# A change to a kernel

A Trainium2 kernel in raw Bass. Each change is traced through the code before it is run; then its result is given, and at the end why.

## The reference

~~~python
import numpy as np
import jax
import jax.numpy as jnp
def _softmax(x, axis=-1):
    return jax.nn.softmax(x, axis=axis)
def _gelu(x):
    return jax.nn.gelu(x, approximate=True)
def _silu(x):
    return jax.nn.silu(x)
def _sigmoid(x):
    return jax.nn.sigmoid(x)
def _layernorm(x, axis=-1, eps=1e-05):
    m = jnp.mean(x, axis=axis, keepdims=True)
    v = jnp.var(x, axis=axis, keepdims=True)
    return (x - m) / jnp.sqrt(v + eps)
def _scatter_add(tgt, idx, src, axis=0):
    return tgt.at[idx].add(src)
def _segment_sum(src, seg, n):
    return jax.ops.segment_sum(src, seg, n)
kernel_name = 'mk_seq_preln_d1_jaxref_r8_99ad74'
def setup_inputs(seed: int=0):
    np.random.seed(seed)
    _w = jnp.asarray
    def _L0_attn_setup():
        import jax, jax.numpy as jnp
        import numpy as np
        import math
        HIDDEN = 512
        NUM_HEADS = 32
        HEAD_DIM = HIDDEN // NUM_HEADS
        SCALE = 1.0 / HEAD_DIM
        def _alibi_slopes(n_heads: int) -> np.ndarray:
            cp2 = 2 ** math.floor(math.log2(n_heads))
            base = 2 ** (-2 ** (-(math.log2(cp2) - 3)))
            slopes = base ** np.arange(1, cp2 + 1, dtype=np.float32)
            if cp2 != n_heads:
                extra_base = 2 ** (-2 ** (-(math.log2(2 * cp2) - 3)))
                n_rem = min(cp2, n_heads - cp2)
                extra = extra_base ** np.arange(1, 1 + 2 * n_rem, 2, dtype=np.float32)
                slopes = np.concatenate([slopes, extra])
            return slopes.astype(np.float32)
        key = jax.random.key(seed)
        k1, k2, k3, k4, k5 = jax.random.split(key, 5)
        B, S = (2, 256)
        return {'hidden_states': jax.random.normal(k1, (B, S, HIDDEN), dtype=jnp.float32), 'w_attn': jax.random.normal(k2, (HIDDEN, 3 * HIDDEN), dtype=jnp.float32) * 0.02, 'b_attn': jnp.zeros((3 * HIDDEN,), dtype=jnp.float32), 'w_proj': jax.random.normal(k3, (HIDDEN, HIDDEN), dtype=jnp.float32) * 0.02, 'b_proj': jnp.zeros((HIDDEN,), dtype=jnp.float32)}
    _L0_attn_in = _L0_attn_setup()
    def _L0_ffn_setup():
        import jax, jax.numpy as jnp
        import numpy as np
        HIDDEN = 512
        INTER = 1376
        key = jax.random.key(seed)
        k0, k1, k2, k3 = jax.random.split(key, 4)
        scale_h = 1.0 / np.sqrt(HIDDEN)
        scale_i = 1.0 / np.sqrt(INTER)
        return {'x': jax.random.normal(k0, (4, 32, HIDDEN), dtype=jnp.float32), 'w_gate': jax.random.normal(k1, (INTER, HIDDEN), dtype=jnp.float32) * scale_h, 'w_up': jax.random.normal(k2, (INTER, HIDDEN), dtype=jnp.float32) * scale_h, 'w_down': jax.random.normal(k3, (HIDDEN, INTER), dtype=jnp.float32) * scale_i}
    _L0_ffn_in = _L0_ffn_setup()
    _d = {'L0_attn_hidden_states': _L0_attn_in['hidden_states'], 'L0_attn_w_attn': _L0_attn_in['w_attn'], 'L0_attn_b_attn': _L0_attn_in['b_attn'], 'L0_attn_w_proj': _L0_attn_in['w_proj'], 'L0_attn_b_proj': _L0_attn_in['b_proj'], 'L0_ffn_w_gate': _L0_ffn_in['w_gate'], 'L0_ffn_w_up': _L0_ffn_in['w_up'], 'L0_ffn_w_down': _L0_ffn_in['w_down']}
    _x0 = _d['L0_attn_hidden_states']
    _d['L0_attn_hidden_states'] = jax.random.normal(jax.random.fold_in(jax.random.key(seed), 1), (4, 512, 512), dtype=_x0.dtype)
    del _x0
    return _d
def reference(L0_attn_hidden_states, L0_attn_w_attn, L0_attn_b_attn, L0_attn_w_proj, L0_attn_b_proj, L0_ffn_w_gate, L0_ffn_w_up, L0_ffn_w_down):
    def _L0_attn_ref(hidden_states, w_attn, b_attn, w_proj, b_proj):
        import jax, jax.numpy as jnp
        import numpy as np
        import math
        HIDDEN = 512
        NUM_HEADS = 32
        HEAD_DIM = HIDDEN // NUM_HEADS
        SCALE = 1.0 / HEAD_DIM
        def _alibi_slopes(n_heads: int) -> np.ndarray:
            cp2 = 2 ** math.floor(math.log2(n_heads))
            base = 2 ** (-2 ** (-(math.log2(cp2) - 3)))
            slopes = base ** np.arange(1, cp2 + 1, dtype=np.float32)
            if cp2 != n_heads:
                extra_base = 2 ** (-2 ** (-(math.log2(2 * cp2) - 3)))
                n_rem = min(cp2, n_heads - cp2)
                extra = extra_base ** np.arange(1, 1 + 2 * n_rem, 2, dtype=np.float32)
                slopes = np.concatenate([slopes, extra])
            return slopes.astype(np.float32)
        B, S, _ = hidden_states.shape
        H, D = (NUM_HEADS, HEAD_DIM)
        qkv = hidden_states @ w_attn + b_attn
        q, k, v = jnp.split(qkv, 3, axis=-1)
        q = q.reshape(B, S, H, D)
        k = k.reshape(B, S, H, D)
        v = v.reshape(B, S, H, D)
        scores = jnp.einsum('bqhd,bkhd->bhqk', q, k) * SCALE
        slopes = jnp.asarray(_alibi_slopes(H))
        pos = jnp.arange(S)
        rel = pos[None, :] - pos[:, None]
        bias = slopes[:, None, None] * rel[None, :, :]
        causal = rel <= 0
        scores = jnp.where(causal[None, None], scores + bias[None], -jnp.inf)
        attn = jax.nn.softmax(scores, axis=-1)
        out = jnp.einsum('bhqk,bkhd->bqhd', attn, v).reshape(B, S, HIDDEN)
        return out @ w_proj + b_proj
    def _L0_ffn_ref(x, w_gate, w_up, w_down):
        import jax, jax.numpy as jnp
        import numpy as np
        HIDDEN = 512
        INTER = 1376
        gate = jax.nn.silu(jnp.einsum('bsh,ih->bsi', x, w_gate))
        up = jnp.einsum('bsh,ih->bsi', x, w_up)
        return jnp.einsum('bsi,hi->bsh', gate * up, w_down)
    x = L0_attn_hidden_states
    x = x + _L0_attn_ref(_layernorm(x, axis=-1), L0_attn_w_attn, L0_attn_b_attn, L0_attn_w_proj, L0_attn_b_proj)
    x = x + _L0_ffn_ref(_layernorm(x, axis=-1), L0_ffn_w_gate, L0_ffn_w_up, L0_ffn_w_down)
    return x
_drawn_inputs = setup_inputs
def setup_inputs(seed=0):
    import zlib
    import numpy as np
    out = dict(_drawn_inputs(seed))
    spreads = {'L0_attn_b_attn': (0.0, 0.1), 'L0_attn_b_proj': (0.0, 0.1)}
    factors = {}
    for name, (base, spread) in spreads.items():
        noise = np.random.default_rng([zlib.crc32(name.encode()), seed]).standard_normal(out[name].shape)
        drawn = base * np.exp(spread * noise) if base else spread * noise
        out[name] = jnp.asarray(drawn.astype(out[name].dtype))
    for name, factor in factors.items():
        out[name] = (out[name] * factor).astype(out[name].dtype)
    return out
~~~

## The kernel

This version passes the check below. Parts that the changes do not touch are left out, as marked.

~~~python
from contextlib import ExitStack
import numpy as np
import concourse.bass as bass
from concourse import mybir
F32 = mybir.dt.float32
F32R = mybir.dt.float32r
BF16 = mybir.dt.bfloat16
ACT = mybir.ActivationFunctionType
ALU = mybir.AluOpType
AX = mybir.AxisListType
P = 128
B, S, D = 4, 512, 512
H, HD = 32, 16
F = 1376
KT = D // P
TT = S // P
HG = P // HD
G = H // HG
NQ = H // 4
QG = NQ // G
SLOTS = 4
FT = (F + P - 1) // P
EPS = 1e-5
NEG = -1e30
Q_TERM = (0, 1, 2, 0, 1, 0)
K_TERM = (0, 0, 0, 1, 1, 2)
TERMS = len(Q_TERM)
ROW_X = TERMS * HD
K_MAX = ROW_X + 1
K_EXP = ROW_X + 5
T_TILES, S_TILES = ((0,), (1, 3), (2,)), ((3,), (2,), (0, 1))
WIDE = (512, 512, 256)
COL0 = (0, 512, 1024)
NBLK = sum(WIDE) // P
BM_AT, BM_N = (12, 8, 3), (4, 3, 3)
PT_RING = 6
TILES = ([("V", 0), ("V", 1), ("Q", 1), ("K", 1), ("V", 2), ("M", 0), ("V", 3), ("M", 1), ("Q", 2), ("K", 2)]
# ... lines 38 to 42 left out
TILE_BANK = [BANKS[kind][i] for kind, i in TILES]
BY_ACT = "TQKV"
BY_DVE = "TQKMP"
def act_reads(n):
    return sum(kind in BY_ACT for kind, _ in TILES[:n + 1])
def dve_reads(n):
    return sum(kind in BY_DVE for kind, _ in TILES[:n + 1])
# ... lines 50 to 55 left out
def made_in(b, g):
    return (b - 1, G - 1) if g == 0 else (b, g - 1)
# ... lines 58 to 60 left out
def slopes():
    start = 2.0 ** (-(2.0 ** -(np.log2(H) - 3)))
    return (start ** np.arange(1, H + 1, dtype=np.float32)).astype(np.float32)
def bf16_part(x):
    return (x.view(np.uint32) & np.uint32(0xFFFF0000)).view(np.float32)
def extra_rows():
    s, parts = slopes() * np.float32(HD), []
    for _ in range(3):
        p = bf16_part(s)
        parts.append(np.repeat(p[:, None], S, 1))
        s = s - p
    pos = np.arange(S, dtype=np.float32) - S // 2
    one = np.ones(S, np.float32)
    return np.concatenate(parts), np.stack([pos, one, pos, one, pos])
def rounds(b, per, k=0):
    return (b + 1) * per + k
def wait_apart(eng, apart, semaphore, value):
    eng.wait_ge(semaphore, value)
    eng.sem_inc(apart, 1)
def statistics(dve, src, stats, t):
    return dve.bn_stats(stats[:, t, :], src[:, t, :])
def moments(dve, stats, mv, moments_ready):
    for t in range(TT):
        last = dve.bn_aggr(mv[:, t, :], stats[:, t, :])
    last.then_inc(moments_ready, 1)
def normalise(dve, src, dst, mv, rstd, moments_ready, rstd_ready, count):
    dve.wait_ge(moments_ready, count)
    dve.wait_ge(rstd_ready, count)
    for t in range(TT):
        last = dve.tensor_scalar(dst[:, t, :], src[:, t, :], mv[:, t, 0:1], rstd[:, t:t + 1], ALU.subtract, ALU.mult)
    return last
def inverse_deviation(pool, apart, mv, rstd, minus_half, moments_ready, var_ready, rstd_ready, count):
    wait_apart(pool, apart, moments_ready, count)
    pool.tensor_scalar(mv[:, :, 1], mv[:, :, 1], EPS, None, ALU.add).then_inc(var_ready, 1)
    pool.wait_ge(var_ready, count)
    pool.tensor_tensor(rstd[:, :], mv[:, :, 1], minus_half[:, :], ALU.pow).then_inc(rstd_ready, 1)
def kernel_body(nc, x_d, wqkv_d, bqkv_d, wproj_d, bproj_d, wgu_d, wd_d, qx_d, kx_d, out_d):
    with ExitStack() as whole:
        bank = [whole.enter_context(nc.psum_tensor(f"bank{i}", [P, 512], F32)) for i in range(8)]
        ident = whole.enter_context(nc.sbuf_tensor("ident", [P, P], F32))
        minus_half = whole.enter_context(nc.sbuf_tensor("minus_half", [P, TT], F32))
        fT_hi = whole.enter_context(nc.sbuf_tensor("fT_hi", [P, KT, S], F32R))
        fT_lo = whole.enter_context(nc.sbuf_tensor("fT_lo", [P, KT, S], F32R))
# ... lines 104 to 106 left out
        tokens_dram = nc.dram_tensor("tokens_dram", [2 * B, TT, P, D], F32, kind="Internal").ap()
        attention(nc, x_d, wqkv_d, bqkv_d, wproj_d, bproj_d, qx_d, kx_d, tokens_dram, bank, ident, minus_half, fT_hi, fT_lo,
                  wgu_d, wgu_first, first_in, x1_stored)
        ffn(nc, tokens_dram, wgu_d, wd_d, out_d, bank, ident, minus_half, fT_hi, fT_lo, wgu_first, first_in,
            x1_stored)
def attention(nc, x_d, wqkv_d, bqkv_d, wproj_d, bproj_d, qx_d, kx_d, tokens_dram, bank, ident, minus_half, fT_hi, fT_lo,
              wgu_d, wgu_first, first_in, x1_stored):
    x_v = x_d.rearrange("b (t p) d -> b t p d", p=P)
    stack_dram = nc.dram_tensor("stack_dram", [2, G, TERMS, P, S], BF16, kind="Internal").ap()
    slopes_dram = nc.dram_tensor("slopes_dram", [3, H, S], BF16, kind="Internal").ap()
    k_rows_dram = nc.dram_tensor("k_rows_dram", [K_EXP - ROW_X, S], BF16, kind="Internal").ap()
    inv_dram = nc.dram_tensor("inv_dram", [COMPACT, HG, S], F32, kind="Internal").ap()
    pv_dram = nc.dram_tensor("pv_dram", [G, QG * P, S], F32, kind="Internal").ap()
    with ExitStack() as ctx:
        def sb(name, shape, dt=F32):
            return ctx.enter_context(nc.sbuf_tensor(name, shape, dt))
        def sem(name):
            return ctx.enter_context(nc.semaphore(name))
        wqkv_hi = sb("wqkv_hi", [P, KT, 3 * D], F32R)
        wqkv_lo = sb("wqkv_lo", [P, KT, 3 * D], F32R)
        wproj_hi = sb("wproj_hi", [P, KT, D], F32R)
        wproj_lo = sb("wproj_lo", [P, KT, D], F32R)
        bias_qkv = sb("bias_qkv", [P, 3 * G])
# ... lines 130 to 136 stand in the diff
        rstd = sb("rstd", [P, TT])
        aT_hi = sb("aT_hi", [P, G, S], F32R)
        aT_lo = sb("aT_lo", [P, G, S], F32R)
        part = sb("part", [P, 2, 3, S], BF16)
        rest = sb("rest", [P, S])
        q_st = sb("q_st", [P, SLOTS, 4, S], BF16)
        k_st = sb("k_st", [P, SLOTS, 4, S], BF16)
        pt = sb("pt", [P, PT_RING, NBLK * P])
        v_nat = sb("v_nat", [P, TT, H, 2 * HD])
# ... lines 146 to 149 left out
        weighed = sb("weighed", [P, 4, S])
# ... lines 151 to 154 left out
        xr = pt[:, XR_SLOTS[0]:XR_SLOTS[-1] + 1, :].rearrange("p a b -> p (a b)")[:, 0:TT * D].rearrange("p (t d) -> p t d", t=TT)
        pt_flat, n = pt[:, :, :].rearrange("p a b -> p (a b)"), KT * 3 * D
        wqkv_raw = pt_flat[:, 0:n].rearrange("p (k n) -> p k n", k=KT)
        wproj_raw = weighed
        row_sums = sb("row_sums", [P, HG * S // P])
        qx_raw = pt_flat[0:3 * H, n:n + S]
        kx_raw = pt_flat[ROW_X:K_EXP, n + S:n + 2 * S]
        qx_sb = q_st[0:3 * H, SLOTS - 1, 0, :]
        kx_sb = q_st[ROW_X:K_EXP, SLOTS - 1, 1, :]
        rows_in = sem("rows_in")
        bias_in = sem("bias_in")
        wqk_in = [sem(f"wqk_in{k}") for k in range(KT)]
        wv_in = sem("wv_in")
        wproj_in = sem("wproj_in")
        bproj_in = sem("bproj_in")
        zeroed = sem("zeroed")
        masks_made = sem("masks_made")
# ... lines 172 to 174 left out
        rows_cast = sem("rows_cast")
        rows_stored = sem("rows_stored")
        k_rows_in = sem("k_rows_in")
        copied = sem("copied")
        x_in = [sem(f"x_in{t}") for t in range(TT)]
        apart = {e: sem(f"apart_{e}") for e in ("sp", "pool", "dve", "pe")}
        step_done = sem("step_done")
        moments_ready = sem("moments_ready")
        var_ready = sem("var_ready")
        rstd_ready = sem("rstd_ready")
# ... lines 185 to 189 left out
        p3_done = sem("p3_done")
        parts_stored = [sem("q_stored"), sem("k_stored")]
        stacked = [sem(f"stacked{s}") for s in range(SLOTS)]
        s_done = sem("s_done")
        s_maxed = sem("s_maxed")
        m_ready = sem("m_ready")
# ... lines 196 to 201 stand in the diff
        row_sums_in = sem("row_sums_in")
        inverted = sem("inverted")
        inv_stored = sem("inv_stored")
# ... lines 205 to 209 left out
        xr_biased = sem("xr_biased")
        x1_ready = sem("x1_ready")
        block = ctx.enter_context(nc.Block())
        UNITS = 3 * H
        QU = 3 * 4
        STACK_INCS = 3 * 16
        HALVES = 2
        HS = S // HALVES
        PARTS_INCS = 3 * 16
        def stacked_count(b, c):
            return rounds(b - 1, 2 * STACK_INCS, 2 * STACK_INCS) if c < QG else rounds(
                b, 2 * STACK_INCS, (2 if c >= QG + SLOTS else 1) * STACK_INCS)
        @block.sync
        def _(sp):
            for t in range(TT):
                sp.dma_start(xt[:, t, :], x_v[0, t]).then_inc(x_in[t], 16)
            sp.dma_start(qx_raw, qx_d).then_inc(rows_in, 16)
            sp.dma_start(kx_raw, kx_d).then_inc(rows_in, 16)
            for k in range(KT):
                sp.dma_start(wqkv_raw[:, k, 0:2 * D], wqkv_d[k * P:(k + 1) * P, 0:2 * D]).then_inc(wqk_in[k], 16)
            with nc.allow_non_contiguous_dma(reason="biases, once, a column per partition"):
                sp.dma_start(bias_qkv[:, :], bqkv_d.rearrange("(c p) -> p c", p=P)).then_inc(bias_in, 16)
            sp.dma_start(wqkv_raw[:, :, 2 * D:3 * D],
                         wqkv_d.rearrange("(k p) n -> p k n", p=P)[:, :, 2 * D:3 * D]).then_inc(wv_in, 16)
            sp.dma_start(wproj_raw[:, :, :], wproj_d.rearrange("(k p) n -> p k n", p=P)).then_inc(wproj_in, 16)
            sp.dma_start(bproj[:, :], bproj_d.rearrange("(a d) -> a d", a=1).broadcast_to([P, D])).then_inc(bproj_in, 16)
            for s, n in ([(x, (G - 1) * PARTS_INCS) for x in parts_stored] + [(x, NQ // 2 * 32) for x in m_placed]
                         + [(stacked[s], (1 if s < QG else 2) * STACK_INCS) for s in range(SLOTS)]
                         + [(x, NQ // 2 * 16) for x in pv_stored]
                         + [(row_sums_in, COMPACT * 16), (inv_stored, COMPACT * 16), (attn_in, G * 32),
                            (xr_in, XR_INCS), (x1_stored, XR_INCS)]):
                sp.sem_inc(s, n)
            sp.wait_ge(rows_cast, 2)
            sp.dma_start(slopes_dram.rearrange("a h s -> (a h) s"), qx_sb).then_inc(rows_stored, 16)
            sp.dma_start(k_rows_dram, kx_sb).then_inc(rows_stored, 16)
            sp.wait_ge(rows_stored, 32)
            sp.dma_start(k_st[ROW_X:K_EXP, :, :, :].rearrange("p a h s -> p (a h) s"),
                         k_rows_dram.rearrange("p (a s) -> p a s", a=1).broadcast_to([K_EXP - ROW_X, SLOTS * 4, S])
                         ).then_inc(k_rows_in, 16)
            def store_parts(b, g):
                b, n = made_in(b, g)
                q_parts, k_parts = part[:, 0, :, :], part[:, 1, :, :]
                sources = ((q_parts[:, 0:3, :], q_parts[:, 0:2, :], q_parts[:, 0:1, :]),
                           [k_parts[:, i:i + 1, :].broadcast_to([P, m, S]) for i, m in enumerate((3, 2, 1))])
                for c in range(2):
                    sp.wait_ge(p3_done, rounds(b, 2 * G, 2 * n + c + 1))
                    for r, m, src in zip((0, 3, 5), (3, 2, 1), sources[c]):
                        sp.dma_start(stack_dram[c, g, r:r + m].rearrange("r p s -> p r s"), src).then_inc(parts_stored[c], 16)
            def load_stacks(b, c):
                g, at, s = c // QG, c % QG * 4, c % SLOTS
                wait_apart(sp, apart["sp"], t_done, rounds(b, UNITS, QU * (c + 1 - SLOTS)))
                made, n = made_in(b, g)
                for i, st in enumerate((q_st, k_st)):
                    sp.wait_ge(parts_stored[i], rounds(made, G * PARTS_INCS, (n + 1) * PARTS_INCS))
                    sp.dma_start(st[0:ROW_X, s, :, :], stack_dram[i, g].rearrange("r (e h) s -> (r e) h s", h=HG)
                                 [:, at:at + 4, :]).then_inc(stacked[s], 16)
                sp.dma_start(q_st[ROW_X:K_EXP:2, s, :, :], slopes_dram[:, 4 * c:4 * c + 4, :]).then_inc(stacked[s], 16)
            store_parts(0, 0)
            for c in range(QG):
                load_stacks(0, c)
            sp.dma_start(wgu_first[:, :, :, :], wgu_d[0]).then_inc(first_in, 16)
            sp.dma_start(tokens_dram[1].rearrange("t p d -> (t p) d"), x_d[1]).then_inc(copied, 16)
            with sp.Fori(0, B) as b:
                def load_next_tokens():
                    wait_apart(sp, apart["sp"], tile_done, rounds(b - 1, NT, TILE_AT["T", KT - 1] + 1))
                    wait_apart(sp, apart["sp"], copied, (b + 1) * 16)
                    wait_apart(sp, apart["sp"], x1_stored, rounds(b, XR_INCS, 0))
# ... lines 277 to 281 left out
                def load_row_sums(g):
                    for i in range(2):
                        sp.wait_ge(pv_stored[i], rounds(b, G * 16, (g + 1) * 16))
                    sp.dma_start(row_sums[:, :], pv_dram[g].rearrange("(h e) (a s) -> h e a s", e=2 * HD, a=P // HG)
                                 [:, HD, :, :]).then_inc(row_sums_in, 16)
                def load_group(g):
                    rows = pv_dram[g].rearrange("(h e) s -> h e s", e=2 * HD)
                    sums_src = rows[:, HD:2 * HD, :]
                    if g < COMPACT:
                        wait_apart(sp, apart["sp"], inverted, rounds(b, COMPACT, g + 1))
                        sp.dma_start(inv_dram[g].rearrange("h (a s) -> h a s", a=P // HG), row_sums[:, :]).then_inc(inv_stored, 16)
                        wait_apart(sp, apart["sp"], inv_stored, rounds(b, COMPACT * 16, (g + 1) * 16))
                        sums_src = inv_dram[g].rearrange("h (o s) -> h o s", o=1).broadcast_to([HG, HD, S])
                    wait_apart(sp, apart["sp"], attn_split, rounds(b, G * HALVES, g * HALVES))
                    for i in range(2):
                        sp.wait_ge(pv_stored[i], rounds(b, G * 16, (g + 1) * 16))
# ... lines 298 to 304 left out
                for c in range(1, NQ):
                    if c in (1, 3):
                        store_parts(b, 2 + c // 2)
                    if c + SLOTS - 1 < NQ:
                        load_stacks(b, c + SLOTS - 1)
                    if c == NQ - 1:
                        wait_apart(sp, apart["sp"], pv_done, rounds(b, NQ, NQ - 1))
# ... lines 312 to 321 left out
                load_group(G - 1)
# ... lines 323 to 325 left out
                for t in range(TT):
                    wait_apart(sp, apart["sp"], x1_ready, rounds(b, TT, t + 1))
                    sp.dma_start(tokens_dram[b + B, t], xr[:, t, :]).then_inc(x1_stored, 16)
            for s in parts_stored:
                sp.wait_ge(s, rounds(B - 1, G * PARTS_INCS, G * PARTS_INCS))
            for s in stacked:
                sp.wait_ge(s, rounds(B - 1, 2 * STACK_INCS, 2 * STACK_INCS))
            sp.wait_ge(copied, (B + 1) * 16)
            for t in range(TT):
# ... lines 335 to 353 stand in the diff
                pool.wait_ge(w_hi_done, k + 1)
                pool.tensor_tensor(wqkv_lo[:, k, 0:2 * D], wqkv_raw[:, k, 0:2 * D], wqkv_hi[:, k, 0:2 * D].bitcast(F32),
                                   ALU.subtract).then_inc(w_split, 1)
            def third_parts(b, g):
                b, n = made_in(b, g)
                for c in range(2):
                    wait_apart(pool, apart["pool"], p2_done, rounds(b, 2 * G, 2 * n + c + 1))
                    pool.tensor_tensor(part[:, c, 2, :], rest[:, :], part[:, c, 1, :], ALU.subtract).then_inc(p3_done, 1)
# ... lines 362 to 370 stand in the diff
                last.then_inc(xr_biased, 1)
                third_parts(b + 1, 0)
        @block.scalar
        def _(act):
            for s, n in ((act_read, ACT_READS - KT - 2), (exp_done, UNITS), (pv_copied, NQ), (p2_done, 2 * G - 2),
                         (attn_hi, G * HALVES)):
# ... lines 377 to 380 left out
            def transposed_hi(b):
                for k in range(KT):
                    n = TILE_AT["T", k]
                    act.wait_ge(tile_done, rounds(b, NT, n + 1))
                    act.copy(fT_hi[:, k, :], bank[TILE_BANK[n]][:, :]).then_inc(act_read, 1)
# ... lines 386 to 389 left out
            def first_part(b, c, g):
# ... lines 391 to 393 left out
                act.wait_ge(parts_stored[c], rounds(b, G * PARTS_INCS, n * PARTS_INCS))
                act.activation(part[:, c, 0, :], bank[TILE_BANK[tile]][:, :], ACT.Identity,
                               bias=bias_qkv[:, c * G + g:c * G + g + 1]).then_inc(act_read, 1)
# ... lines 397 to 407 left out
            with act.Fori(0, B) as b:
                def copy_values(t):
                    n = TILE_AT["V", t]
                    act.wait_ge(tile_done, rounds(b, NT, n + 1))
                    act.copy(v_nat[:, t, :, 0:HD],
                             bank[TILE_BANK[n]][:, :].rearrange("p (h e) -> p h e", e=HD)).then_inc(act_read, 1)
                def exponentials(h):
                    if h == 0:
                        act.wait_ge(w_split, 2)
                        act.wait_ge(rows_cast, 2)
                        act.wait_ge(w_split_v, v_split_count())
                    if h >= PT_RING:
                        act.wait_ge(pv_done, rounds(b, NQ, (h - PT_RING) // 4 + 1))
                    elif h in XR_SLOTS:
                        act.wait_ge(x1_stored, rounds(b, XR_INCS, 0))
                    for k in range(3):
                        act.wait_ge(t_done, rounds(b, UNITS, 3 * h + k + 1))
                        act.activation(pt[:, h % PT_RING, COL0[k]:COL0[k] + WIDE[k]], bank[3 + k][:, 0:WIDE[k]],
                                       ACT.Exp, scale=1.0 / HD).then_inc(exp_done, 1)
                def copy_pv(c):
# ... lines 428 to 430 left out
                    act.wait_ge(pv_stored[c % 2], rounds(b, G * 16, c // 2 * 16))
                    act.copy(pv_raw[:, c % 2, :], bank[6][:, :]).then_inc(pv_copied, 1)
                def attention_hi(g):
                    if g == 0:
                        act.wait_ge(tile_done, rounds(b, NT, 0))
                    for i in range(HALVES):
                        at = slice(i * HS, (i + 1) * HS)
                        act.wait_ge(attn_ready, rounds(b, G * HALVES, g * HALVES + i + 1))
                        act.activation(aT_hi[:, g, at], attnT[:, at], ACT.Identity,
                                       bias=bias_qkv[:, 2 * G + g:2 * G + g + 1]).then_inc(attn_hi, 1)
                def place_maxima(c):
                    n = 4 * TT
                    act.wait_ge(dve_read, rounds(b, DVE_READS, dve_reads(TILE_AT["M", c])))
                    for a in range(2):
                        row = ROW_X + 1 + 2 * a
# ... lines 446 to 476 left out
                attention_hi(G - 1)
        @block.vector
        def _(dve):
            for s, n in ((step_done, STEPS), (dve_read, DVE_READS - KT - 2 - TT), (s_maxed, UNITS), (m_ready, NQ),
                         (inverted, COMPACT), (attn_ready, G * HALVES), (attn_split, G * HALVES), (x1_ready, TT)):
# ... lines 482 to 487 left out
            for t in range(TT):
                dve.wait_ge(x_in[t], 16)
                last = statistics(dve, xt, stats, t)
            first_step(last)
            moments(dve, stats, mv, moments_ready)
            normalise(dve, xt, xt, mv, rstd, moments_ready, rstd_ready, 1).then_inc(normed, 1)
            dve.wait_ge(rows_in, 32)
            dve.tensor_copy(qx_sb, qx_raw).then_inc(rows_cast, 1)
            dve.tensor_copy(kx_sb, kx_raw).then_inc(rows_cast, 1)
            for k in range(2, KT):
                dve.wait_ge(w_hi_done, k + 1)
                first_step(dve.tensor_tensor(wqkv_lo[:, k, 0:2 * D], wqkv_raw[:, k, 0:2 * D],
                                             wqkv_hi[:, k, 0:2 * D].bitcast(F32), ALU.subtract))
            assert first_steps[0] == qk_split_count()
            def transposed_lo(b):
                for k in range(KT):
                    n = TILE_AT["T", k]
                    dve.wait_ge(act_read, rounds(b, ACT_READS, act_reads(n)))
                    dve.tensor_tensor(fT_lo[:, k, :], bank[TILE_BANK[n]][:, :], fT_hi[:, k, :].bitcast(F32),
# ... lines 507 to 513 left out
            def done(b, kind, i):
                n = TILE_AT[kind, i]
                dve.wait_ge(tile_done, rounds(b, NT, n + 1))
                if kind in BY_ACT:
                    dve.wait_ge(act_read, rounds(b, ACT_READS, act_reads(n)))
                return bank[TILE_BANK[n]]
            def remainder(b, c, g):
                b, n = made_in(b, g)
                src = done(b, "QK"[c], g)
                dve.wait_ge(p3_done, rounds(b, 2 * G, 2 * n + c))
# ... lines 524 to 532 left out
            with dve.Fori(0, B) as b:
                steps = [0]
                def step(ins):
                    steps[0] += 1
                    ins.then_inc(step_done, 1)
                    wait_apart(dve, apart["dve"], step_done, rounds(b, STEPS, steps[0]))
                def block_maxima(h):
                    for k in range(3):
                        dve.wait_ge(s_done, rounds(b, UNITS, 3 * h + k + 1))
# ... lines 542 to 544 left out
                def row_maxima(c):
                    dve.wait_ge(s_maxed, rounds(b, UNITS, QU * (c + 1)))
# ... lines 547 to 555 left out
                def invert_sums(g, q):
                    dve.wait_ge(attn_in, rounds(b, G * 32, (g + 1) * 32))
                    return dve.reciprocal(sums[:, q * P:(q + 1) * P], sums[:, q * P:(q + 1) * P])
                def divide(g, halves=range(HALVES)):
                    if g < COMPACT:
                        dve.wait_ge(attn_in, rounds(b, G * 32, (g + 1) * 32))
                    for i in halves:
                        at = slice(i * HS, (i + 1) * HS)
                        dve.tensor_tensor(attnT[:, at], attnT[:, at], sums[:, at], ALU.mult).then_inc(attn_ready, 1)
                def attention_lo(g, halves=range(HALVES)):
                    if g == 0:
                        dve.wait_ge(tile_done, rounds(b, NT, 0))
                    for i in halves:
                        at = slice(i * HS, (i + 1) * HS)
                        dve.wait_ge(attn_hi, rounds(b, G * HALVES, g * HALVES + i + 1))
# ... lines 571 to 587 left out
                for c in range(NQ):
                    for i in range(4):
# ... lines 590 to 603 left out
                        if i in (0, 2) and c in (1, 2):
                            t = 2 * (c - 1) + i // 2
                            dve.wait_ge(x_in[t], (b + 2) * 16)
                            last = statistics(dve, xt, stats, t)
# ... lines 608 to 613 left out
                    if c == NQ - 2:
                        divide(1)
                        normalise(dve, xt, xt, mv, rstd, moments_ready, rstd_ready, b + 2).then_inc(normed, 1)
                        attention_lo(1)
                    if c == NQ - 1:
                        for q in range(4):
                            last = invert_sums(2, q)
                        step(last)
# ... lines 622 to 627 left out
                step(invert_sums(3, 1))
# ... lines 629 to 631 left out
                step(invert_sums(3, 3))
                divide(3, (1,))
                attention_lo(3, (1,))
                dve.wait_ge(xr_biased, rounds(b, 1, 1))
                for t in range(TT):
                    dve.tensor_tensor(xr[:, t, :], done(b, "P", t)[:, :], xr[:, t, :], ALU.add).then_inc(dve_read, 1)
                    dve.wait_ge(dve_read, rounds(b, DVE_READS, dve_reads(TILE_AT["P", t])))
                    dve.sem_inc(x1_ready, 1)
                assert steps[0] == STEPS, (steps[0], STEPS)
        @block.tensor
# ... lines 642 to 648 stand in the diff
                    n = TILE_AT["T", k]
                    for t in range(TT):
                        last = pe.transpose(bank[TILE_BANK[n]][:, t * P:(t + 1) * P], xt[:, t, k * P:(k + 1) * P], ident[:, :])
                    last.then_inc(tile_done, 1)
            def free(b, kind, i):
                n = TILE_AT[kind, i]
# ... lines 655 to 657 left out
                return bank[TILE_BANK[n]]
            def project(b, c, g, parts=(0, 1, 2, 3)):
# ... lines 660 to 664 left out
                at = c * D + g * P
                out = free(b, "QK"[c], g) if parts[0] == 0 else bank[TILE_BANK[TILE_AT["QK"[c], g]]]
                last = exact_product(pe, out, [(wqkv_hi[:, k, at:at + P], wqkv_lo[:, k, at:at + P],
                                                fT_hi[:, k, :], fT_lo[:, k, :]) for k in parts],
                                     start=(parts[0] == 0), stop=(parts[-1] == KT - 1))
                if parts[-1] == KT - 1:
                    last.then_inc(tile_done, 1)
# ... lines 672 to 676 left out
            with pe.Fori(0, B) as b:
                def values(t, parts=(0, 1, 2, 3)):
                    if t == 0:
                        pe.wait_ge(w_split_v, v_split_count())
                    out = free(b, "V", t) if parts[0] == 0 else bank[TILE_BANK[TILE_AT["V", t]]]
                    last = exact_product(pe, out, [(fT_hi[:, k, t * P:(t + 1) * P], fT_lo[:, k, t * P:(t + 1) * P],
                                                    wqkv_hi[:, k, 2 * D:3 * D], wqkv_lo[:, k, 2 * D:3 * D])
                                                   for k in parts], start=(parts[0] == 0), stop=(parts[-1] == KT - 1))
                    if parts[-1] == KT - 1:
                        last.then_inc(tile_done, 1)
                def scores(h):
                    c, s = h // 4, h // 4 % SLOTS
                    if h == 0:
                        pe.wait_ge(k_rows_in, 16)
                        pe.wait_ge(dve_read, rounds(b - 1, DVE_READS, dve_reads(TILE_AT["K", 0])))
                    if h % 4 == 0:
                        pe.wait_ge(stacked[s], stacked_count(b, c))
                    for k, tiles in enumerate(S_TILES):
                        pe.wait_ge(s_maxed, rounds(b, UNITS, 3 * h + k - 2))
                        at = 0
                        for t in tiles:
                            n = (t + 1) * P
                            pe.matmul(bank[k][:, at:at + n], q_st[0:K_MAX, s, h % 4, t * P:(t + 1) * P],
                                      k_st[0:K_MAX, s, h % 4, 0:n], start=True, stop=False)
                            last = pe.matmul(bank[k][:, at + n - P:at + n], identb[:, :], mask_qk[:, :],
                                             start=False, stop=True)
                            at += n
                        last.then_inc(s_done, 1)
                def transpose_maxima(c):
                    out = free(b, "M", c)
                    wait_apart(pe, apart["pe"], m_ready, rounds(b, NQ, c + 1))
                    pe.transpose(out[0:2 * 4 * TT, 0:P // 2].bitcast(BF16),
                                 mparts[:, :, :].rearrange("p a n -> p (a n)"), identb[:, :]).then_inc(tile_done, 1)
                def shifted_scores(h):
                    c, s = h // 4, h // 4 % SLOTS
# ... lines 712 to 715 left out
                        pe.wait_ge(m_placed[c % 2], rounds(b, NQ // 2 * 32, (c // 2 + 1) * 32))
                    for k, tiles in enumerate(T_TILES):
                        pe.wait_ge(exp_done, rounds(b, UNITS, 3 * h + k - 2))
# ... lines 719 to 735 stand in the diff
                        n = S - t * P
                        for j in range(4):
                            last = pe.matmul(bank[6][32 * j:32 * j + 32, t * P:S], v_nat[:, t, 4 * c + j, :],
                                             pt[:, (4 * c + j) % PT_RING, at:at + n], start=(t == 0), stop=(t == TT - 1))
                    if parts[-1] == TT - 1:
                        last.then_inc(pv_done, 1)
# ... lines 742 to 747 left out
                def project_out():
                    for k in range(G):
                        if k == 0:
                            pe.wait_ge(w_split_v, v_split_count() + 1)
                        for t in range(TT):
                            half = t * P // HS
                            pe.wait_ge(attn_split, rounds(b, G * HALVES, k * HALVES + half + 1))
                            rows = slice(t * P, (t + 1) * P)
                            out = free(b, "P", t) if k == 0 else bank[TILE_BANK[TILE_AT["P", t]]]
                            last = exact_product(pe, out, [(aT_hi[:, k, rows], aT_lo[:, k, rows], wproj_hi[:, k, :],
                                                            wproj_lo[:, k, :])], start=(k == 0), stop=(k == G - 1))
                            if k == G - 1:
                                last.then_inc(tile_done, 1)
# ... lines 761 to 784 left out
                pe.wait_ge(s_maxed, rounds(b, UNITS, UNITS))
# ... lines 786 to 795 left out
def exact_product(pe, out, operands, start=True, stop=True):
    passes = [p for a_hi, a_lo, b_hi, b_lo in operands for p in ((a_hi, b_hi), (a_hi, b_lo), (a_lo, b_hi))]
    for i, (a, c) in enumerate(passes):
        last = pe.matmul(out[:, :], a, c, start=(start and i == 0), stop=(stop and i == len(passes) - 1))
    return last
def ffn(nc, tokens_dram, wgu_d, wd_d, out_d, bank, ident, minus_half, hT_hi, hT_lo, wgu_first, first_in, x1_stored):
    out_v = out_d.rearrange("b (t p) d -> b t p d", p=P)
    RAW = 3
    T_BANK = (6, 7, 4, 5)
    with ExitStack() as ctx:
        def sb(name, shape, dt=F32):
            return ctx.enter_context(nc.sbuf_tensor(name, shape, dt))
        def sem(name):
            return ctx.enter_context(nc.semaphore(name))
# ... lines 810 to 818 left out
        mv = sb("mv2", [P, TT, 2])
        rstd = sb("rstd2", [P, TT])
# ... lines 821 to 831 left out
        apart = {e: sem(f"apart2_{e}") for e in ("sp", "pool", "dve")}
        moments_ready = sem("moments_ready2")
        var_ready = sem("var_ready2")
        rstd_ready = sem("rstd_ready2")
# ... lines 836 to 851 left out
        def _(sp):
# ... lines 853 to 861 left out
            def run_block(b):
                wait_apart(sp, apart["sp"], t_done, (b + 1) * KT)
                for t in range(TT):
                    sp.dma_start(hn[:, t, :], tokens_dram[(b + 1) % B + B, t]).then_inc(hn_in[t], 16)
                wait_apart(sp, apart["sp"], out_stored, rounds(b, TT * 16, 0))
# ... lines 867 to 871 left out
                for t in range(TT):
                    wait_apart(sp, apart["sp"], out_ready, rounds(b, TT, t + 1))
# ... lines 874 to 884 left out
        def _(pool):
            pool.sem_inc(var_ready, 1)
            pool.sem_inc(rstd_ready, 1)
# ... lines 888 to 890 left out
        def _(act):
# ... lines 892 to 899 left out
            def transposed_hi(n):
                for k in range(KT):
                    act.wait_ge(t_done, n * KT + k + 1)
                    act.copy(hT_hi[:, k, :], bank[T_BANK[k]][:, :]).then_inc(hi_done, 1)
            def run_block(b):
                def gate(f):
                    act.wait_ge(gate_done, rounds(b, FT, f + 1))
                    act.wait_ge(gu_done, rounds(b, FT, f - 1))
                    act.activation(silu[:, f % 2, :], bank[4 + 2 * (f % 2)][:, :], ACT.Silu).then_inc(silu_done, 1)
# ... lines 909 to 924 left out
        def _(dve):
# ... lines 926 to 939 left out
            def token_moments(n):
                wait_apart(dve, apart["dve"], stats_made, (n + 1) * TT)
                moments(dve, stats, mv, moments_ready)
            def normalised(n):
                normalise(dve, hn, hn, mv, rstd, moments_ready, rstd_ready, n + 1).then_inc(normed, 1)
# ... lines 945 to 949 left out
            def run_block(b):
# ... lines 951 to 969 left out
                for t in range(TT):
                    dve.wait_ge(sum_done, b * TT + t + 1)
                    dve.tensor_tensor(x1[:, t, :], bank[t][:, :], x1[:, t, :], ALU.add).then_inc(out_ready, 1)
# ... lines 973 to 978 left out
        def _(pe):
            for s, n in ((t_done, KT), (gate_done, FT), (up_done, FT), (down_done, FT)):
                pe.sem_inc(s, n)
            def transpose_tokens(b):
                pe.wait_ge(normed, b + 2)
                for k in range(KT):
                    if k in (0, 2):
                        pe.wait_ge(gu_done, rounds(b, FT, FT - 1 + k // 2))
                    for t in range(TT):
                        last = pe.transpose(bank[T_BANK[k]][:, t * P:(t + 1) * P], hn[:, t, k * P:(k + 1) * P], ident[:, :])
                    last.then_inc(t_done, 1)
            def run_block(b):
# ... lines 991 to 1000 left out
                def down(f):
# ... lines 1002 to 1006 left out
                    for t in range(TT):
                        cols = slice(t * P, (t + 1) * P)
                        for i, (a, w) in enumerate(((gu_hi, wd_hi), (gu_hi, wd_lo), (gu_lo, wd_hi))):
                            last = pe.matmul(bank[t][:, :], a[:, f % 2, cols], w[:, f, :],
                                             start=(f == 0 and i == 0), stop=(f == FT - 1 and i == 2))
                        if f == FT - 1:
                            last.then_inc(sum_done, 1)
                    if f < FT - 1:
                        last.then_inc(down_done, 1)
# ... lines 1016 to 1052 left out
~~~

## The check

Each version is built for the chip and then run in the instruction-level simulator with its race detector on. The run must end, and the outputs must be finite and agree with the reference within bounds. A version can fail by a data race, a semaphore race, a deadlock, NaN or inf, wrong values, a read of memory that it has not written, or a refusal by the build. The simulator fills memory that was never written with NaN and refuses most reads of bytes that still belong to an earlier tile. The race detector takes semaphore waits and drains, with what follows from them, as order. Queue order serves between TensorE's matmuls and transposes, except in the row-tile case below; on another engine it does not order a compute instruction's write after an earlier compute instruction's read, whatever the distance. It also counts as data races, when nothing orders them, two engines on one PSUM bank and 32-partition quadrant, reads included; two matmuls from different row tiles of one tiling mode into one bank and quadrant; and two Pool instructions in which different Q7 cores both read or both write the same 16 partitions, the cores being counted from each operand's start partition. A wait on an engine's compute instruction covers its earlier compute instructions. Most reads of SBUF or PSUM bytes last written under another tensor's name are refused, padding included.

## Change 1, to the kernel above

~~~diff
--- before.py
+++ after.py
@@ -130,7 +130,6 @@
         bproj = sb("bproj", [P, D])
         identb = sb("identb", [P, P], BF16)
         mask_qk = sb("mask_qk", [P, P], BF16)
-        mask_kq = sb("mask_kq", [P, P], BF16)
         xt = sb("xt", [P, TT, D])
         stats = sb("stats", [P, TT, 6])
         mv = sb("mv", [P, TT, 2])
@@ -196,6 +195,7 @@
         m_placed = [sem(f"m_placed{i}") for i in range(2)]
         t_done = sem("t_done")
         exp_done = sem("exp_done")
+        masked = sem("masked")
         pv_done = sem("pv_done")
         pv_copied = sem("pv_copied")
         pv_stored = [sem(f"pv_stored{i}") for i in range(2)]
@@ -335,19 +335,18 @@
                 sp.wait_ge(x_in[t], 16 * (B + 1))
         @block.gpsimd
         def _(pool):
-            for m in (ident, identb, mask_qk, mask_kq):
+            for m in (ident, identb, mask_qk):
                 pool.memset(m[:, :], 0.0).then_inc(zeroed, 1)
             pool.memset(minus_half[:, :], -0.5).then_inc(zeroed, 1)
             pool.memset(bm[:, :, :], NEG).then_inc(zeroed, 1)
             pool.memset(v_nat[:, :, :, HD:2 * HD], 1.0).then_inc(zeroed, 1)
-            pool.wait_ge(zeroed, 7)
+            pool.wait_ge(zeroed, 6)
             for m in (ident, identb):
                 pool.affine_select(out=m[:, :], in_=m[:, :], compare_op=ALU.not_equal, fill=1.0, base=0,
                                    pattern=[[-1, P]], channel_multiplier=1).then_inc(masks_made, 1)
-            for m, sign in ((mask_qk, 1), (mask_kq, -1)):
-                pool.affine_select(out=m[:, :], in_=m[:, :], compare_op=ALU.is_ge, fill=NEG, base=0,
-                                   pattern=[[-sign, P]], channel_multiplier=sign).then_inc(masks_made, 1)
-            for s, n in ((p3_done, 2 * G - 2), (xr_biased, 1)):
+            pool.affine_select(out=mask_qk[:, :], in_=mask_qk[:, :], compare_op=ALU.is_ge, fill=NEG, base=0,
+                               pattern=[[-1, P]], channel_multiplier=1).then_inc(masks_made, 1)
+            for s, n in ((p3_done, 2 * G - 2), (xr_biased, 1), (masked, H)):
                 pool.sem_inc(s, n)
             inverse_deviation(pool, apart["pool"], mv, rstd, minus_half, moments_ready, var_ready, rstd_ready, 1)
             for k in range(2):
@@ -362,9 +361,22 @@
             third_parts(0, 0)
             pool.wait_ge(bproj_in, 16)
             with pool.Fori(0, B) as b:
-                for g in range(1, G):
-                    third_parts(b, g)
-                inverse_deviation(pool, apart["pool"], mv, rstd, minus_half, moments_ready, var_ready, rstd_ready, b + 2)
+                def clear_future(h):
+                    wait_apart(pool, apart["pool"], exp_done, rounds(b, UNITS, 3 * h + 3))
+                    head = pt[:, h % PT_RING, :]
+                    blocks = head[:, 0:2 * S].rearrange("p (t q) -> p t q", t=2)[:, :, 0:P]
+                    pool.affine_select(out=blocks, in_=blocks, compare_op=ALU.is_ge, fill=0.0, base=0,
+                                       pattern=[[0, 2], [1, P]], channel_multiplier=-1)
+                    blocks = head[:, 2 * S - P:2 * S + P].rearrange("p (t q) -> p t q", t=2)
+                    pool.affine_select(out=blocks, in_=blocks, compare_op=ALU.is_ge, fill=0.0, base=0,
+                                       pattern=[[0, 2], [1, P]], channel_multiplier=-1).then_inc(masked, 1)
+                third_parts(b, 1)
+                for h in range(H):
+                    clear_future(h)
+                    if h in (5, 14):
+                        third_parts(b, 2 + h // 14)
+                    if h == 18:
+                        inverse_deviation(pool, apart["pool"], mv, rstd, minus_half, moments_ready, var_ready, rstd_ready, b + 2)
                 wait_apart(pool, apart["pool"], xr_in, rounds(b, XR_INCS, XR_INCS))
                 for t in range(TT):
                     last = pool.tensor_tensor(xr[:, t, :], xr[:, t, :], bproj[:, :], ALU.add)
@@ -642,7 +654,7 @@
         def _(pe):
             for s, n in ((tile_done, TILE_AT["T", 0]), (s_done, UNITS), (t_done, UNITS), (pv_done, NQ)):
                 pe.sem_inc(s, n)
-            pe.wait_ge(masks_made, 4)
+            pe.wait_ge(masks_made, 3)
             def transpose_tokens(b):
                 pe.wait_ge(normed, b + 2)
                 for k in range(KT):
@@ -719,17 +731,15 @@
                         at = 0
                         for t in tiles:
                             n = S - t * P
-                            pe.matmul(bank[3 + k][:, at:at + n], k_st[0:K_EXP, s, h % 4, t * P:(t + 1) * P],
-                                      q_st[0:K_EXP, s, h % 4, t * P:S], start=True, stop=False)
-                            last = pe.matmul(bank[3 + k][:, at:at + P], identb[:, :], mask_kq[:, :],
-                                             start=False, stop=True)
+                            last = pe.matmul(bank[3 + k][:, at:at + n], k_st[0:K_EXP, s, h % 4, t * P:(t + 1) * P],
+                                             q_st[0:K_EXP, s, h % 4, t * P:S], start=True, stop=True)
                             at += n
                         last.then_inc(t_done, 1)
                 def weigh_values(c, parts=(0, 1, 2, 3)):
                     if c == 0:
                         pe.wait_ge(dve_read, rounds(b, DVE_READS, dve_reads(TILE_AT["Q", 2])))
                     if parts[0] == 0:
-                        pe.wait_ge(exp_done, rounds(b, UNITS, QU * (c + 1)))
+                        pe.wait_ge(masked, rounds(b, H, 4 * (c + 1)))
                         pe.wait_ge(pv_copied, rounds(b, NQ, c))
                     for t in parts:
                         at = (0, 4 * P, 8 * P, 7 * P)[t]
~~~

### Trace

1. The hunks, in order.
 - `mask_kq` is no longer allocated.
 - A semaphore `masked` is added.
 - The Pool setup drops one memset (`zeroed` 7 to 6) and one select (`masks_made` 4 to 3), and seeds `masked` with H = 32.
 - The Pool loop gains `clear_future(h)`, two in-place `affine_select` on `pt` per head. `third_parts` for g = 2, 3 move after heads 5 and 14, and `inverse_deviation` after head 18.
 - PE waits `masks_made` for 3.
 - `shifted_scores` loses the mask matmul on banks 3 to 5, so the score matmul carries start and stop.
 - `weigh_values` waits on `masked` in place of `exp_done`.

2. Setup counts. The memsets are ident, identb, mask_qk, minus_half, bm and v_nat, which is 6, matching `pool.wait_ge(zeroed, 6)`. The selects are ident, identb and mask_qk, which is 3, matching `pe.wait_ge(masks_made, 3)`. The scores pass still uses `mask_qk`; the only printed reader of `mask_kq` was the removed matmul. These close.

3. Do the selects cover the four diagonal blocks? `T_TILES` is ((0,), (1, 3), (2,)) and `COL0` is 0, 512, 1024. Tile 0 occupies 0..511, tile 1 occupies 512..895, tile 3 occupies 896..1023, and tile 2 occupies 1024..1279. Each tile starts with its diagonal block, at columns 0, 512, 896 and 1024. The first select takes `head[:, 0:1024]` as two rows of 512, first 128 columns: 0..127 and 512..639. The second takes `head[:, 896:1152]` as two runs of 128: 896 and 1024. All four are covered, and the two selects are disjoint.

4. Is the sign right? The partition is key p and the column is query q. The pattern `[[0, 2], [1, P]]` with `channel_multiplier=-1` gives q - p, kept where it is at least 0. Key ≤ query is kept and the rest becomes 0.0, so numerator and the ones-column sum both drop future keys. The operands are F32 in SBUF, legal for Pool, which may not touch PSUM.

5. Order around `pt`. Pool waits `exp_done` at rounds(b, 96, 3h+3): for b = 0, 99 at h = 0, 147 at h = 16 and 192 at h = 31. The seed is UNITS = 96, so each value is reached exactly when the head's three exps have finished. `masked` is on the second select; a wait on it covers the first. PE waits (b+1)*32 + 4(c+1): 36 for c = 0 and 64 for c = 7, and the seed makes that exact.
   Slot reuse: head 6 rewrites slot 0 after `pv_done` 1 of the round, and that product waited on `masked`, so Pool's writes are ordered before it. The xr load waits `pv_done` for NQ - 1, which covers heads through 27. Part of the XR_SLOTS definition is left out; the 2048 columns of xr fit two slots of 1280, and heads 28 to 31 use slots 4, 5, 0, 1.

6. Do two neighbouring Pool selects race between Q7 cores? The Trainium skill's GPSIMD page says core k owns partitions 16k..16k+15 and that consecutive Pool instructions are no barrier between cores. All operands start at partition 0 and span 128, so each core meets only its own partitions, and the columns differ. Closed.

7. Can the moved `third_parts` deadlock? `third_parts(b, 2)` now waits for exp of head 5 (`exp_done` 18 in the round). Head 5 belongs to chunk 1 and needs M 1, which stands before Q 2 and K 2 in the printed part of `TILES`. Its stacks (chunk 1, group 0) are loaded beforehand, and h < PT_RING needs no `pv_done`. `store_parts(b, 2)` feeds chunk 4, first used at head 16.
   `third_parts(b, 3)` waits for head 14, which needs `pv_done` 3, hence `masked` 12, hence heads 0 to 11 and the group 2 parts. Its stacks are chunk 3, loaded from group 1. It feeds chunk 6, head 24. The exact places of `remainder` on DVE are among the left-out lines; nothing printed shows a cycle.
   `inverse_deviation` at head 18 needs moments from statistics taken at c = 1, 2, and its reader `normalise` stands at c = 6. No cycle is visible.

8. Bank state. Each unit now starts with `start=True` for each tile. Bank 4 holds tile 1 at 0..383 and tile 3 at 384..511. The second start clears the bank's bits but not the data, and tile 1 is already complete, so nothing is lost.

9. What does Exp now see in the upper triangle? Before, `mask_kq` added NEG = -1e30 there, so Exp gave 0. Now the raw shifted score enters `ACT.Exp, scale=1.0 / HD`. The extra rows carry slope*16 times key position, minus the row maximum. The maximum comes from the `scores` pass, still masked by `mask_qk`, so it covers causal keys only and sits near slope times the query position.
   The exponent for a future key is then about slope*(k - q) plus a small score difference. `slopes()` starts at 2^(-(2^-2)) = 0.841 for head 0. At k - q = 127 in any diagonal block this is 106.8. Score terms are small: q and k have spread near sqrt(512)*0.02 = 0.45, so a 16-long dot product over 16 is about 0.05.

10. Does 106.8 fit? fp32 overflows in exp above 88.7. For head 0, k - q from about 106 to 127 exceeds it, and head 1 (slope 0.707, 89.8 at 127) touches it. `pt` is F32 and no clamp stands between bank and Exp, so Exp writes +inf into `pt` on the first head of the first batch, on every schedule.

11. Does the inf reach an output? The select replaces values rather than multiplying by a mask, so the overflowed entries become 0.0 before `weigh_values`, which waits on `masked`. Final outputs would stay finite. The inf is nevertheless produced by an instruction on the way, and nothing prevents it.

12. Weighing. Geometry, counts, slot ordering and bank state close, and no deadlock shows in printed lines. The certain event is the overflow of Exp in head 0's diagonal blocks, before any select can hide it. The forecast is an inf met on the way. The remaining doubt is whether an intermediate inf that is then overwritten is tolerated, in which case the version would pass.

Verdict before the run: it produces NaN or inf (chance of passing: 35 in 100).

### Result

The version produced NaN or inf.

~~~text
NonfiniteError: dt.float32@bank3_set:[[512, 128], [1, 512]]_acted has 253 nonfinite elements, 0.38604736328125%
~~~

## Trying a fix

Steps 9 and 10 found it: `bank3_set` is head 0's Exp on bank 3, and differences 106 to 127 in one diagonal block number 22*23/2 = 253. A repair must bound Exp's input for heads 0 and 1; masking only these on PE suffices.

~~~diff
--- before.py
+++ after.py
@@ -732,6 +732,10 @@
                         for t in tiles:
                             n = S - t * P
+                            steep = bool(slopes()[h] * P > 80.0)
                             last = pe.matmul(bank[3 + k][:, at:at + n], k_st[0:K_EXP, s, h % 4, t * P:(t + 1) * P],
-                                             q_st[0:K_EXP, s, h % 4, t * P:S], start=True, stop=True)
+                                             q_st[0:K_EXP, s, h % 4, t * P:S], start=True, stop=not steep)
+                            if steep:
+                                last = pe.matmul(bank[3 + k][:, at:at + P], mask_qk[:, :], identb[:, :],
+                                                 start=False, stop=True)
                             at += n
                         last.then_inc(t_done, 1)
~~~

With `mask_qk` stationary and `identb` moving, the product is the transposed mask, so heads 0 and 1 get NEG on future keys and Exp gives 0. Head 2 peaks near 0.595*127 = 75.5, below 88.7, and Pool zeroes its finite values. No tile, semaphore or count changes. The risk is a fault that the inf hid, such as a race or deadlock from the moved `third_parts` among left-out lines. Chance of passing: 77 in 100.

The patched version deadlocked.

~~~text
DeadlockException: Deadlock detected!
simulate(): machine quiescent with 12 timeline(s) still parked — deadlock:
  Core 0: DVE waits for PL, PL waits for ACT, ACT waits for DVE.
  The program has branches, so an instruction said to be still to come may never run.
  Core 0: DVE is stuck at I-1729 (TensorScalarPtr, kernel.py:536): p3_done (Sem137) is 10 and must be >= 11. PL I-495 (TensorTensor, kernel.py:360) adds 1 on each pass of its loop, and PL is stuck in that loop at I-536; 7 more instructions would add to it.
  Core 0: PL is stuck at I-536 (EventSemaphore, just before kernel.py:368): exp_done (Sem150) is 111 and must be >= 114. ACT I-842 (Activation, kernel.py:437) adds 1 on each pass of its loop, and ACT is stuck in that loop at I-927; 95 more instructions would add to it.
[cut]
~~~

### A second try, on top of the first

No inf is reported now: the first fault is gone and a deadlock that it hid shows. The message, cut after two timelines, has DVE in `remainder` for K of group 2, waiting `p3_done` 8+2*1+1 = 11. Pool adds that in `third_parts(b, 2)`, placed after head 5, and waits `exp_done` 96+18 = 114. ACT stands at 111, after head 4, waiting for DVE. The moved call sets it off. It must precede the wait for head 5. `weigh_values` needs `masked` only in fours, so heads 3 to 6 release the same product, and after head 3 asks least of ACT. Group 3 after head 14 likely has the same slip; after head 11 it releases the same product with fewer exponentials.

~~~diff
--- before.py
+++ after.py
@@ -374,6 +374,6 @@
                 for h in range(H):
                     clear_future(h)
-                    if h in (5, 14):
-                        third_parts(b, 2 + h // 14)
+                    if h in (3, 11):
+                        third_parts(b, 2 + h // 11)
                     if h == 18:
                         inverse_deviation(pool, apart["pool"], mv, rstd, minus_half, moments_ready, var_ready, rstd_ready, b + 2)
~~~

DVE had already passed its wait for K 2's tile, so third part Q can be made without head 5, then K, and ACT moves on. The order of `p3_done` increments and their totals stay. Waiting after heads 3 and 11 withholds no fourth head that the old places supplied. The remaining risk is group 3: its `remainder` calls are left out and may be needed before head 11, or a race may show. Chance of passing: 76 in 100.

The patched version passed the check.

The run confirms the two hunks together: heads 0 and 1 masked on PE, `third_parts` after heads 3 and 11. It does not show that group 3 needed moving; that was a guess at left-out lines. The patch cures both faults. It gives up dropping the mask matmul for two heads, and the bound for the others rests on small scores. The patched version was not run on a chip.

## Why change 1 failed

The removed matmul `identb[:, :], mask_kq[:, :]` had added `NEG` to the future half of each diagonal block in PSUM, ahead of `ACT.Exp`; that protected the passing kernel. `clear_future` writes 0.0 only afterwards, and the simulator refuses the non-finite activation result. The overflow rule is arithmetic from the code, and the first message confirms it.

The code overwrites the infs before `weigh_values` reads them, so a chip may give finite outputs. How the select treats inf there is open (not run).

The second fault has its own rule: Pool takes its queue in order, so a call whose increment another engine awaits may not stand behind a wait that can be met only after that engine has passed the point where it awaits the increment. The old Pool loop had no wait on `exp_done` at all, which protected it. That ACT waits for DVE comes from the second message; its printed part does not name the line where ACT waits.

The trace in hindsight. Steps 9 and 10 decided the first result. The doubt in step 12, whether an inf that is overwritten later is tolerated, is settled for the simulator: it is refused at the activation. Step 7 found no cycle in the printed lines but rested on left-out lines for `remainder`; once the overflow was gone, the second run showed that `third_parts(b, 2)` after head 5 does deadlock. Step 5 rested partly on left-out lines around the xr load, and the patched version passed with that load untouched. Whether `third_parts(b, 3)` after head 14 would deadlock was never run alone.

To carry over. When a mask added before an exponential is moved to a select after it, compute the largest unmasked exponent (here steepest slope times the widest future distance left in the block) against the fp32 limit of 88.7. When a call moves behind a new wait in its queue, check that the wait can be met without that call.
